# Stacking the split halves into the projection operand: DMA shape and semaphore counts

A Trainium2 kernel in raw Bass, reviewed for correctness before it was run.

## The reference

~~~python
import numpy as np
import jax
import jax.numpy as jnp
def _softmax(x, axis=-1):
    return jax.nn.softmax(x, axis=axis)
def _gelu(x):
    return jax.nn.gelu(x, approximate=True)
def _silu(x):
    return jax.nn.silu(x)
def _sigmoid(x):
    return jax.nn.sigmoid(x)
def _layernorm(x, axis=-1, eps=1e-05):
    m = jnp.mean(x, axis=axis, keepdims=True)
    v = jnp.var(x, axis=axis, keepdims=True)
    return (x - m) / jnp.sqrt(v + eps)
def _scatter_add(tgt, idx, src, axis=0):
    return tgt.at[idx].add(src)
def _segment_sum(src, seg, n):
    return jax.ops.segment_sum(src, seg, n)
kernel_name = 'mk_dlrm_tower_d1_rec_r8_107fd1'
def setup_inputs(seed: int=0):
    np.random.seed(seed)
    _w = jnp.asarray
    def _rec_inputs():
        import jax
        import jax.numpy as jnp
        _tk = jax.random.key(seed)
        dense_ctx = jax.random.normal(jax.random.fold_in(_tk, 190), (2048, 16), jnp.float32)
        ids = jnp.stack([jax.random.randint(jax.random.fold_in(_tk, 200 + f), (2048,), 0, v, jnp.int32) for f, v in enumerate([125000, 1250, 1000, 1000, 1000, 1000, 1250, 1250, 1250, 1000, 1000, 1250, 1000, 125000, 12500, 1250, 1250, 12500, 125000, 1000, 1250, 1000, 12500, 12500, 1250, 1250, 1000, 1250, 1250, 1250, 1250, 1250, 12500, 1250, 1000, 1250, 1000, 12500, 12500])], axis=1)
        tbl_0 = 0.05 * jax.random.normal(jax.random.fold_in(_tk, 500 + 0), (125000, 64), jnp.float32)
        tbl_1 = 0.05 * jax.random.normal(jax.random.fold_in(_tk, 500 + 1), (1250, 64), jnp.float32)
        tbl_2 = 0.05 * jax.random.normal(jax.random.fold_in(_tk, 500 + 2), (1000, 64), jnp.float32)
        tbl_3 = 0.05 * jax.random.normal(jax.random.fold_in(_tk, 500 + 3), (1000, 64), jnp.float32)
        tbl_4 = 0.05 * jax.random.normal(jax.random.fold_in(_tk, 500 + 4), (1000, 64), jnp.float32)
        tbl_5 = 0.05 * jax.random.normal(jax.random.fold_in(_tk, 500 + 5), (1000, 64), jnp.float32)
        tbl_6 = 0.05 * jax.random.normal(jax.random.fold_in(_tk, 500 + 6), (1250, 64), jnp.float32)
        tbl_7 = 0.05 * jax.random.normal(jax.random.fold_in(_tk, 500 + 7), (1250, 64), jnp.float32)
        tbl_8 = 0.05 * jax.random.normal(jax.random.fold_in(_tk, 500 + 8), (1250, 64), jnp.float32)
        tbl_9 = 0.05 * jax.random.normal(jax.random.fold_in(_tk, 500 + 9), (1000, 64), jnp.float32)
        tbl_10 = 0.05 * jax.random.normal(jax.random.fold_in(_tk, 500 + 10), (1000, 64), jnp.float32)
        tbl_11 = 0.05 * jax.random.normal(jax.random.fold_in(_tk, 500 + 11), (1250, 64), jnp.float32)
        tbl_12 = 0.05 * jax.random.normal(jax.random.fold_in(_tk, 500 + 12), (1000, 64), jnp.float32)
        tbl_13 = 0.05 * jax.random.normal(jax.random.fold_in(_tk, 500 + 13), (125000, 64), jnp.float32)
        tbl_14 = 0.05 * jax.random.normal(jax.random.fold_in(_tk, 500 + 14), (12500, 64), jnp.float32)
        tbl_15 = 0.05 * jax.random.normal(jax.random.fold_in(_tk, 500 + 15), (1250, 64), jnp.float32)
        tbl_16 = 0.05 * jax.random.normal(jax.random.fold_in(_tk, 500 + 16), (1250, 64), jnp.float32)
        tbl_17 = 0.05 * jax.random.normal(jax.random.fold_in(_tk, 500 + 17), (12500, 64), jnp.float32)
        tbl_18 = 0.05 * jax.random.normal(jax.random.fold_in(_tk, 500 + 18), (125000, 64), jnp.float32)
        tbl_19 = 0.05 * jax.random.normal(jax.random.fold_in(_tk, 500 + 19), (1000, 64), jnp.float32)
        tbl_20 = 0.05 * jax.random.normal(jax.random.fold_in(_tk, 500 + 20), (1250, 64), jnp.float32)
        tbl_21 = 0.05 * jax.random.normal(jax.random.fold_in(_tk, 500 + 21), (1000, 64), jnp.float32)
        tbl_22 = 0.05 * jax.random.normal(jax.random.fold_in(_tk, 500 + 22), (12500, 64), jnp.float32)
        tbl_23 = 0.05 * jax.random.normal(jax.random.fold_in(_tk, 500 + 23), (12500, 64), jnp.float32)
        tbl_24 = 0.05 * jax.random.normal(jax.random.fold_in(_tk, 500 + 24), (1250, 64), jnp.float32)
        tbl_25 = 0.05 * jax.random.normal(jax.random.fold_in(_tk, 500 + 25), (1250, 64), jnp.float32)
        tbl_26 = 0.05 * jax.random.normal(jax.random.fold_in(_tk, 500 + 26), (1000, 64), jnp.float32)
        tbl_27 = 0.05 * jax.random.normal(jax.random.fold_in(_tk, 500 + 27), (1250, 64), jnp.float32)
        tbl_28 = 0.05 * jax.random.normal(jax.random.fold_in(_tk, 500 + 28), (1250, 64), jnp.float32)
        tbl_29 = 0.05 * jax.random.normal(jax.random.fold_in(_tk, 500 + 29), (1250, 64), jnp.float32)
        tbl_30 = 0.05 * jax.random.normal(jax.random.fold_in(_tk, 500 + 30), (1250, 64), jnp.float32)
        tbl_31 = 0.05 * jax.random.normal(jax.random.fold_in(_tk, 500 + 31), (1250, 64), jnp.float32)
        tbl_32 = 0.05 * jax.random.normal(jax.random.fold_in(_tk, 500 + 32), (12500, 64), jnp.float32)
        tbl_33 = 0.05 * jax.random.normal(jax.random.fold_in(_tk, 500 + 33), (1250, 64), jnp.float32)
        tbl_34 = 0.05 * jax.random.normal(jax.random.fold_in(_tk, 500 + 34), (1000, 64), jnp.float32)
        tbl_35 = 0.05 * jax.random.normal(jax.random.fold_in(_tk, 500 + 35), (1250, 64), jnp.float32)
        tbl_36 = 0.05 * jax.random.normal(jax.random.fold_in(_tk, 500 + 36), (1000, 64), jnp.float32)
        tbl_37 = 0.05 * jax.random.normal(jax.random.fold_in(_tk, 500 + 37), (12500, 64), jnp.float32)
        tbl_38 = 0.05 * jax.random.normal(jax.random.fold_in(_tk, 500 + 38), (12500, 64), jnp.float32)
        _rk = jax.random.fold_in(_tk, 7)
        W_top1 = 0.0833333 * jax.random.normal(jax.random.fold_in(_tk, 801), (144, 512), jnp.float32)
        W_top2 = 0.0441942 * jax.random.normal(jax.random.fold_in(_tk, 802), (512, 256), jnp.float32)
        W_top3 = 0.0625 * jax.random.normal(jax.random.fold_in(_tk, 803), (256, 1), jnp.float32)
        b_top1 = jnp.zeros((512,), jnp.float32)
        b_top2 = jnp.zeros((256,), jnp.float32)
        return (dense_ctx, ids, tbl_0, tbl_1, tbl_2, tbl_3, tbl_4, tbl_5, tbl_6, tbl_7, tbl_8, tbl_9, tbl_10, tbl_11, tbl_12, tbl_13, tbl_14, tbl_15, tbl_16, tbl_17, tbl_18, tbl_19, tbl_20, tbl_21, tbl_22, tbl_23, tbl_24, tbl_25, tbl_26, tbl_27, tbl_28, tbl_29, tbl_30, tbl_31, tbl_32, tbl_33, tbl_34, tbl_35, tbl_36, tbl_37, tbl_38, W_top1, b_top1, W_top2, b_top2, W_top3)
    dense_ctx, ids, tbl_0, tbl_1, tbl_2, tbl_3, tbl_4, tbl_5, tbl_6, tbl_7, tbl_8, tbl_9, tbl_10, tbl_11, tbl_12, tbl_13, tbl_14, tbl_15, tbl_16, tbl_17, tbl_18, tbl_19, tbl_20, tbl_21, tbl_22, tbl_23, tbl_24, tbl_25, tbl_26, tbl_27, tbl_28, tbl_29, tbl_30, tbl_31, tbl_32, tbl_33, tbl_34, tbl_35, tbl_36, tbl_37, tbl_38, W_top1, b_top1, W_top2, b_top2, W_top3 = _rec_inputs()
    def _L0_rec_setup():
        import jax, jax.numpy as jnp
        import numpy as np
        B, F, E, UNITS = (1024, 39, 64, 128)
        key = jax.random.key(seed)
        k1, k2 = jax.random.split(key)
        embeds = jax.random.normal(k1, (B, F, E), dtype=jnp.float32)
        inner_w = jax.random.normal(k2, (UNITS, F), dtype=jnp.float32) * (2.0 / (UNITS + F)) ** 0.5
        return {'embeds': embeds, 'inner_w': inner_w}
    _L0_rec_all = _L0_rec_setup()
    _L0_rec_in = {k: v for k, v in _L0_rec_all.items() if k in ('inner_w',)}
    del _L0_rec_all
    return {'dense_ctx': dense_ctx, 'ids': ids, 'tbl_0': tbl_0, 'tbl_1': tbl_1, 'tbl_2': tbl_2, 'tbl_3': tbl_3, 'tbl_4': tbl_4, 'tbl_5': tbl_5, 'tbl_6': tbl_6, 'tbl_7': tbl_7, 'tbl_8': tbl_8, 'tbl_9': tbl_9, 'tbl_10': tbl_10, 'tbl_11': tbl_11, 'tbl_12': tbl_12, 'tbl_13': tbl_13, 'tbl_14': tbl_14, 'tbl_15': tbl_15, 'tbl_16': tbl_16, 'tbl_17': tbl_17, 'tbl_18': tbl_18, 'tbl_19': tbl_19, 'tbl_20': tbl_20, 'tbl_21': tbl_21, 'tbl_22': tbl_22, 'tbl_23': tbl_23, 'tbl_24': tbl_24, 'tbl_25': tbl_25, 'tbl_26': tbl_26, 'tbl_27': tbl_27, 'tbl_28': tbl_28, 'tbl_29': tbl_29, 'tbl_30': tbl_30, 'tbl_31': tbl_31, 'tbl_32': tbl_32, 'tbl_33': tbl_33, 'tbl_34': tbl_34, 'tbl_35': tbl_35, 'tbl_36': tbl_36, 'tbl_37': tbl_37, 'tbl_38': tbl_38, 'W_top1': W_top1, 'b_top1': b_top1, 'W_top2': W_top2, 'b_top2': b_top2, 'W_top3': W_top3, 'L0_rec_inner_w': _L0_rec_in['inner_w']}
def reference(dense_ctx, ids, tbl_0, tbl_1, tbl_2, tbl_3, tbl_4, tbl_5, tbl_6, tbl_7, tbl_8, tbl_9, tbl_10, tbl_11, tbl_12, tbl_13, tbl_14, tbl_15, tbl_16, tbl_17, tbl_18, tbl_19, tbl_20, tbl_21, tbl_22, tbl_23, tbl_24, tbl_25, tbl_26, tbl_27, tbl_28, tbl_29, tbl_30, tbl_31, tbl_32, tbl_33, tbl_34, tbl_35, tbl_36, tbl_37, tbl_38, W_top1, b_top1, W_top2, b_top2, W_top3, L0_rec_inner_w):
    import jax
    import jax.numpy as jnp
    def _L0_rec_ref(embeds, inner_w):
        import jax, jax.numpy as jnp
        import numpy as np
        B, F, E, UNITS = (1024, 39, 64, 128)
        delta = jnp.einsum('uf,bfe->bue', inner_w, embeds)
        lp = jnp.sum(delta * delta, axis=-1)
        return lp
    e = jnp.stack([tbl_0[ids[:, 0]], tbl_1[ids[:, 1]], tbl_2[ids[:, 2]], tbl_3[ids[:, 3]], tbl_4[ids[:, 4]], tbl_5[ids[:, 5]], tbl_6[ids[:, 6]], tbl_7[ids[:, 7]], tbl_8[ids[:, 8]], tbl_9[ids[:, 9]], tbl_10[ids[:, 10]], tbl_11[ids[:, 11]], tbl_12[ids[:, 12]], tbl_13[ids[:, 13]], tbl_14[ids[:, 14]], tbl_15[ids[:, 15]], tbl_16[ids[:, 16]], tbl_17[ids[:, 17]], tbl_18[ids[:, 18]], tbl_19[ids[:, 19]], tbl_20[ids[:, 20]], tbl_21[ids[:, 21]], tbl_22[ids[:, 22]], tbl_23[ids[:, 23]], tbl_24[ids[:, 24]], tbl_25[ids[:, 25]], tbl_26[ids[:, 26]], tbl_27[ids[:, 27]], tbl_28[ids[:, 28]], tbl_29[ids[:, 29]], tbl_30[ids[:, 30]], tbl_31[ids[:, 31]], tbl_32[ids[:, 32]], tbl_33[ids[:, 33]], tbl_34[ids[:, 34]], tbl_35[ids[:, 35]], tbl_36[ids[:, 36]], tbl_37[ids[:, 37]], tbl_38[ids[:, 38]]], axis=1)
    z = _L0_rec_ref(e, L0_rec_inner_w)
    z = z.reshape(z.shape[0], -1)
    h = jnp.concatenate([z, dense_ctx], axis=1)
    h = jnp.maximum(h @ W_top1 + b_top1, 0.0)
    h = jnp.maximum(h @ W_top2 + b_top2, 0.0)
    y = h @ W_top3
    return y
_drawn_inputs = setup_inputs
def setup_inputs(seed=0):
    import zlib
    import numpy as np
    out = dict(_drawn_inputs(seed))
    spreads = {'b_top1': (0.0, 0.344), 'b_top2': (0.0, 0.1)}
    factors = {'tbl_0': 7.667,
     'tbl_1': 6.316,
     'tbl_2': 7.191,
     'tbl_3': 8.0,
     'tbl_4': 6.245,
     'tbl_5': 7.473,
     'tbl_6': 6.799,
     'tbl_7': 6.71,
     'tbl_8': 6.822,
     'tbl_9': 7.213,
     'tbl_10': 6.627,
     'tbl_11': 7.554,
     'tbl_12': 7.503,
     'tbl_13': 8.0,
     'tbl_14': 7.05,
     'tbl_15': 6.046,
     'tbl_16': 6.225,
     'tbl_17': 7.23,
     'tbl_18': 6.545,
     'tbl_19': 8.0,
     'tbl_20': 6.564,
     'tbl_21': 7.459,
     'tbl_22': 6.405,
     'tbl_23': 6.855,
     'tbl_24': 6.506,
     'tbl_25': 7.432,
     'tbl_26': 6.481,
     'tbl_27': 5.987,
     'tbl_28': 7.94,
     'tbl_29': 6.66,
     'tbl_30': 8.0,
     'tbl_31': 6.829,
     'tbl_32': 7.129,
     'tbl_33': 6.942,
     'tbl_34': 6.631,
     'tbl_35': 7.569,
     'tbl_36': 6.833,
     'tbl_37': 7.87,
     'tbl_38': 7.973}
    for name, (base, spread) in spreads.items():
        noise = np.random.default_rng([zlib.crc32(name.encode()), seed]).standard_normal(out[name].shape)
        drawn = base * np.exp(spread * noise) if base else spread * noise
        out[name] = jnp.asarray(drawn.astype(out[name].dtype))
    for name, factor in factors.items():
        out[name] = (out[name] * factor).astype(out[name].dtype)
    return out
~~~

## The kernel before

This version passed the check below.

~~~python
from contextlib import ExitStack
import concourse.bass as bass
import numpy as np
from concourse import mybir
F32 = mybir.dt.float32
BF16 = mybir.dt.bfloat16
F16 = mybir.dt.float16
F32R = mybir.dt.float32r
I32 = mybir.dt.int32
ALU = mybir.AluOpType
ACT = mybir.ActivationFunctionType
AX = mybir.AxisListType
P = 128
B, F, E, U = 2048, 39, 64, 128
D, H1, H2 = 16, 512, 256
TB = 128
NB = 2 * TB
STEPS = B // NB
KP = 125
WIDE = (slice(0, 112), slice(112, KP))
PAIR_CH = [8] * 6 + [10] * 3
PAIRS = len(PAIR_CH)
N_ONEHOT = 2 * PAIRS
PARTS = 3
GROUPS = [(0, 1), (2, 3), (4, 5), (6, 7), (8,)]
NG = len(GROUPS)
GROUP_OF = {k: g for g, pairs in enumerate(GROUPS) for k in pairs}
IDS_PARTS = (slice(0, 12), slice(12, N_ONEHOT))
IDS_LAST_GROUP = (2, NG - 1)
GATHERS = F - N_ONEHOT
J = 3
EG = 22
PITCH = J * EG
KT = J * F
UG = 4
UNITS = 6
WIDTH = [min(UG, EG - UG * u) for u in range(UNITS)]
ROWS_J = [J] * (UNITS - 1) + [2]
QUADS = 16
XS = 3
STACKED_BY = [3 * n * 16 for n in ROWS_J]
STACKED_IN = [sum(STACKED_BY[k::XS]) for k in range(XS)]
SQUARES = QUADS // 2
SUMS = QUADS // 4
L = 2 * QUADS
START = -6.5
JOBS = [("look", (n // 2, n % 2), -3.9 + 1.5 * n) for n in range(2 * PAIRS)]
JOBS += [("mlp", part, at) for part, at in enumerate((22.3, 23, 23.8, 24.6))]
assert len(JOBS) % 2 == 0
UNIT_AT = [QUADS * h + 3 * u for h in range(2) for u in range(UNITS)]
TURN_AT = [at - 6 for at in UNIT_AT]
HIGH_LAG = 0.3
STACK_HIGH_LAG = 0.5
STACK_TOP_LAG = 0.9
LOW_LAG = 0.5
STACK_LOW_LAG = 0.8
JOB_LAG = 0.4
FILL_LAG = 0.6
READ_LAG = -0.2
HOT_AT = [(-9.5, -8.5), (-0.5, 0.7), (4, 5), (9.5, 10.5), (15.5, 16.5)]
IDS_AT = (6, 17.5)
LOOKS = 2 * PAIRS
MLP_READS = [2, 4, 6, 7]
MLPS = MLP_READS[-1]
def mlp_jobs(s):
    for n, (kind, part, at) in enumerate(JOBS):
        if kind == "mlp":
            yield n, at - 20 if isinstance(s, int) and s == STEPS - 1 else at
def timetable(rows, s):
    steps = [(at + k * L, k, name, n) for k in (-1, 0, 1) for at, name, n in rows(s + k)
             if START <= at + k * L < START + L]
    return [step[1:] for step in sorted(steps, key=lambda step: step[0])]
def build(nc, tables, ids, ids_by_field, ids16, dense_t, w_t, w1, b1, w2, b2, w3, out):
    with ExitStack() as ctx:
        def sb(name, shape, dt):
            return ctx.enter_context(nc.sbuf_tensor(name, shape, dt))
        def pb(name, shape, dt):
            return ctx.enter_context(nc.psum_tensor(name, shape, dt))
        def sem(name):
            return ctx.enter_context(nc.semaphore(name))
        x_all = sb("x_all", [P, 4, F * PITCH], F32)
        x = [x_all[:, k, :] for k in range(4)]
        x_slots = [t.rearrange("p (f c) -> p f c", c=PITCH) for t in x]
        sq_all = sb("sq_all", [P, 2, TB * 16], F32)
        sq = [sq_all[:, k, :].rearrange("p (b e) -> p b e", e=16) for k in range(2)]
        in_x = x_all[0:KP, 2:4, :].rearrange("p k c -> p (k c)")
        in_sq = sq_all[0:KP, :, :].rearrange("p k c -> p (k c)")
        STAGE = 2 * 10 * E
        homes = [in_x[:, k * STAGE:] for k in range(4)] + [in_sq[:, k * STAGE:] for k in range(3)]
        home_of = [0, 1, 2, 3, 4, 5, 6, 4, 5]
        stage = [homes[home_of[k]][:, 0:2 * ch * E].rearrange("p (q c e) -> p q c e", q=2, c=ch)
                 for k, ch in enumerate(PAIR_CH)]
        idx = [sb(f"idx{k}", [P, F], I32) for k in range(4)]
        idh = sb("idh", [KP, N_ONEHOT, NB], F16)
        onehot = [sb("onehot0", [KP, 8 * 4 * NB], BF16), sb("onehot1", [KP, 10 * 4 * NB], BF16)]
        hot_of = [onehot[g % 2][:, 0:PAIR_CH[pairs[0]] * 2 * len(pairs) * NB]
                  .rearrange("p (c q b) -> p c q b", c=PAIR_CH[pairs[0]], b=NB) for g, pairs in enumerate(GROUPS)]
        table = [sb(f"table{k}", [KP, 2, ch, PARTS, E], BF16) for k, ch in enumerate(PAIR_CH)]
        row_no = {ch: sb(f"row_no{ch}", [KP, ch], F32) for ch in sorted(set(PAIR_CH))}
        xh = [sb(f"xh{k}", [KT, TB * UG], F32R) for k in range(2)]
        xl = [sb(f"xl{k}", [KT, TB * UG], F32R) for k in range(2)]
        xs = [sb(f"xs{k}", [KT, J, TB * UG], F32R) for k in range(XS)]
        ws_f = sb("ws_f", [KT, U], F32)
        ws = sb("ws", [KT, U], F32R)
        ident = sb("ident", [P, P], F32)
        ones = sb("ones", [P, P], F32)
        zp = sb("zp", [P, TB, SUMS], F32)
        z = [sb(f"z{k}", [P, NB], F32) for k in range(2)]
        dense_f = sb("dense_f", [P, NB], F32)
        dense = sb("dense", [P, NB], F32R)
        y = sb("y", [1, NB], F32)
        w1z = sb("w1z", [P, H1], F32)
        w1d = sb("w1d", [P, H1], F32R)
        w2s = sb("w2s", [P, H1 // P, H2], F32)
        w3s = sb("w3s", [P, H2 // P], F32)
        b1s = sb("b1s", [P, H1 // P], F32)
        b2s = sb("b2s", [P, H2 // P], F32)
        h1 = sb("h1", [P, H1 // P, NB], F32)
        w1d_f = h1[:, 0:2, :].rearrange("p k c -> p (k c)")
        h2 = sb("h2", [P, H2 // P, NB], F32)
        ids_f = onehot[1][0:N_ONEHOT, 0:2 * B].bitcast(I32)
        ids_h = h1[0:N_ONEHOT, :, :].rearrange("p k c -> p (k c)").bitcast(F16)
        delta = [pb(f"delta{k}", [P, 2, TB, UG], F32) for k in range(2)]
        turned = [pb(f"turned{k}", [P, TB * UG], F32) for k in range(2)]
        side = [pb(f"side{k}", [P, 512], F32) for k in range(2)]
        idx_in = [sem(f"idx_in{k}") for k in range(4)]
        gathered = [sem(f"gathered{k}") for k in range(4)]
        ids_raw_in = sem("ids_raw_in")
        ids_half = sem("ids_half")
        ids16_out = sem("ids16_out")
        ids_in = [sem(f"ids_in{part}") for part in range(2)]
        tables_in = [sem(f"tables_in{k}") for k in range(PAIRS)]
        ws_in = sem("ws_in")
        w1d_in = sem("w1d_in")
        dense_in = sem("dense_in")
        rest_in = sem("rest_in")
        bias_in = sem("bias_in")
        stored = sem("stored")
        pads_zero = sem("pads_zero")
        ones_set = sem("ones_set")
        dense_zero = sem("dense_zero")
        w1d_zero = sem("w1d_zero")
        ident_set = sem("ident_set")
        rows_set = sem("rows_set")
        part1 = sem("part1")
        rest1 = sem("rest1")
        part2 = sem("part2")
        split = sem("split")
        hot = sem("hot")
        looked = sem("looked")
        filled = sem("filled")
        turned_up = sem("turned_up")
        xh_ready = sem("xh_ready")
        xl_ready = sem("xl_ready")
        stacked = [sem(f"stacked{k}") for k in range(XS)]
        dense_high = sem("dense_high")
        dense_low = sem("dense_low")
        w_high = sem("w_high")
        w_low = sem("w_low")
        projected = sem("projected")
        squared = sem("squared")
        summed = sem("summed")
        z_ready = sem("z_ready")
        mlp_done = sem("mlp_done")
        mlp_read = sem("mlp_read")
        out_row = out.rearrange("b o -> o b")
        at_units = lambda s: s * 2 * UNITS
        at_quads = lambda s: s * 2 * QUADS
        at_looks = lambda s: (s + 1) * LOOKS
        at_groups = lambda s: (s + 1) * NG
        at_mlps = lambda s: (s - 1) * 4
        at_reads = lambda s: (s - 1) * MLPS
        def in_range(s, first=0, last=STEPS - 1):
            return not isinstance(s, int) or first <= s <= last
        def wait(eng, semaphore, value):
            if not isinstance(value, int) or value > 0:
                eng.wait_ge(semaphore, value)
        def wait_stacked(eng, s, h, u):
            if u < 0:
                u += UNITS
                h -= 1
            if isinstance(s, int) and 2 * s + h < 0:
                return
            eng.wait_ge(stacked[u % XS], (s * 2 + h) * STACKED_IN[u % XS] + sum(STACKED_BY[u % XS:u + 1:XS]))
        def wait_projected(eng, s, h, u):
            if u < 0:
                u += UNITS
                h -= 1
            if isinstance(s, int) and 2 * s + h < 0:
                return
            eng.wait_ge(projected, at_quads(s) + QUADS * h + min(3 * u + 3, QUADS))
        def supersteps(eng, step, first, last):
            assert (last - first) % 2 == 1
            with eng.Fori(0, (last - first + 1) // 2) as i:
                for k in range(2):
                    step(i * 2 + (first + k), (first + k) % 2)
        with nc.Block() as block:
            @block.sync
            def _(sp):
                def load_idx(s, k):
                    sp.dma_start(idx[k][:, :], ids[bass.ds((s * 2 + k % 2) * TB, TB), :]).then_inc(idx_in[k], 16)
                def load_ids(s, part):
                    fields = IDS_PARTS[part]
                    src = ids16[bass.ds(s, 1), fields, :].rearrange("s f b -> (s f b)")
                    for rows in WIDE:
                        sp.dma_start(idh[rows, fields, :].rearrange("p f b -> p (f b)"),
                                     src.partition_broadcast(rows.stop - rows.start)).then_inc(ids_in[part], 16)
                def load_dense(s):
                    for i in range(4):
                        sp.dma_start(dense_f[32 * i:32 * i + D, :], dense_t[:, bass.ds((s - 1) * NB, NB)]).then_inc(dense_in, 16)
                def stack_high(s, h, u):
                    sp.wait_ge(xh_ready, at_units(s) + UNITS * h + u + 1)
                    sp.nop(nofuse=True)
                    wait_projected(sp, s, h, u - XS)
                    w = TB * WIDTH[u]
                    for j in range(ROWS_J[u]):
                        sp.dma_start(xs[u % XS][F:2 * F, j, 0:w].bitcast(F32), xh[u % 2][j:KT:J, 0:w].bitcast(F32)).then_inc(stacked[u % XS], 16)
                def stack_low(s, h, u):
                    sp.wait_ge(xl_ready, at_units(s) + UNITS * h + u + 1)
                    w = TB * WIDTH[u]
                    for j in range(ROWS_J[u]):
                        sp.dma_start(xs[u % XS][2 * F:3 * F, j, 0:w].bitcast(F32), xl[u % 2][j:KT:J, 0:w].bitcast(F32)).then_inc(stacked[u % XS], 16)
                load_idx(0, 0)
                load_idx(0, 1)
                for k, ch in enumerate(PAIR_CH):
                    if k >= 7:
                        sp.wait_ge(split, k - 3 + 1)
                    for q in range(2):
                        for rows in WIDE:
                            sp.dma_start(stage[k][rows, q, :, :], tables[2 * k + q].rearrange("(p c) e -> p c e", c=ch)[rows, :, :]).then_inc(tables_in[k], 16)
                    if k == 3:
                        for i in range(3):
                            sp.dma_start(ws_f[F * i:F * i + F, :], w_t).then_inc(ws_in, 16)
                load_idx(1, 2)
                load_idx(1, 3)
                sp.wait_ge(hot, 3)
                load_ids(1, 0)
                sp.wait_ge(w1d_zero, 1)
                for i in range(4):
                    sp.dma_start(w1d_f[32 * i:32 * i + D, :], w1[P:P + D, :]).then_inc(w1d_in, 16)
                sp.wait_ge(hot, NG)
                load_ids(1, 1)
                sp.dma_start(w1z[:, :], w1[0:P, :]).then_inc(rest_in, 16)
                sp.dma_start(w2s[:, :, :], w2.rearrange("(k p) n -> p k n", p=P)).then_inc(rest_in, 16)
                with nc.allow_non_contiguous_dma(reason="small vectors, once"):
                    sp.dma_start(w3s[:, :], w3.rearrange("(k p) o -> p (k o)", p=P)).then_inc(rest_in, 16)
                    sp.dma_start(b1s[:, :], b1.rearrange("(k p) -> p k", p=P)).then_inc(bias_in, 16)
                    sp.dma_start(b2s[:, :], b2.rearrange("(k p) -> p k", p=P)).then_inc(bias_in, 16)
                def rows(s):
                    todo = []
                    if in_range(s):
                        todo += [(at + STACK_HIGH_LAG, "stack high", U) for U, at in enumerate(TURN_AT)]
                        todo += [(at + STACK_LOW_LAG, "stack low", U) for U, at in enumerate(TURN_AT)]
                    if in_range(s, last=STEPS - 3):
                        todo += [(QUADS * h - 5, "idx", h) for h in range(2)]
                        todo += [(IDS_AT[part], "ids", part) for part in range(2)]
                    if in_range(s, first=1, last=STEPS):
                        todo += [(-6.4, "dense", 0)]
                    return todo
                def step(s, p):
                    for k, name, n in timetable(rows, s):
                        if name == "stack high":
                            stack_high(s + k, n // UNITS, n % UNITS)
                        elif name == "stack low":
                            stack_low(s + k, n // UNITS, n % UNITS)
                        elif name == "idx":
                            slot = 2 * ((p + k) % 2) + n
                            sp.wait_ge(gathered[slot], (s + k - (p + k) % 2 + 2) * (8 * GATHERS))
                            sp.nop(nofuse=True)
                            load_idx(s + k + 2, slot)
                        elif name == "ids":
                            sp.wait_ge(hot, at_groups(s + k) + IDS_LAST_GROUP[n] + 1)
                            sp.nop(nofuse=True)
                            load_ids(s + k + 2, n)
                        else:
                            wait(sp, dense_low, s + k - 1)
                            sp.nop(nofuse=True)
                            load_dense(s + k)
                sp.wait_ge(dense_zero, 1)
                step(0, 0)
                step(1, 1)
                supersteps(sp, step, 2, STEPS - 3)
                step(STEPS - 2, 0)
                step(STEPS - 1, 1)
                step(STEPS, 0)
                sp.wait_ge(stored, 16 * STEPS)
            @block.gpsimd
            def _(pool):
                def gather(s, p, first=False):
                    for h in range(2):
                        k = 2 * p + h
                        if not first:
                            pool.wait_ge(turned_up, at_units(s - 2) + UNITS * (h + 1))
                        pool.wait_ge(idx_in[k], 16 if first else s * 8 + (16 - 8 * p))
                        if not first:
                            pool.nop(nofuse=True)
                        for f in range(N_ONEHOT, F):
                            pool.indirect_dma_start(
                                x_slots[k][:, f, 0:E], None, tables[f],
                                bass.IndirectOffsetOnAxis(idx[k][:, f:f + 1], 0),
                            ).then_inc(gathered[k], 16)
                for ch, rows in row_no.items():
                    pool.iota(rows[:, :], [[1, ch]], base=0, channel_multiplier=ch,
                              allow_small_or_imprecise_dtypes=True).then_inc(rows_set, 1)
                pool.wait_ge(ones_set, 1)
                pool.affine_select(ident[:, :], ones[:, :], [[-1, P]], ALU.is_equal, 0.0,
                                   base=0, channel_multiplier=1).then_inc(ident_set, 1)
                gather(0, 0, first=True)
                pool.wait_ge(split, 4)
                pool.wait_ge(ids16_out, 16)
                gather(1, 1, first=True)
                supersteps(pool, gather, 2, STEPS - 1)
            @block.tensor
            def _(pe):
                def free_bank(s, n):
                    known = isinstance(s, int)
                    for back in range(3):
                        for m in reversed(range(n if back == 0 else len(JOBS))):
                            kind, what = JOBS[m][:2]
                            there = not known or (s - back >= 1 if kind == "mlp" else -1 <= s - back < STEPS - 1)
                            if m % 2 == n % 2 and there:
                                if kind == "look":
                                    pe.wait_ge(filled, at_looks(s - back) + 2 * what[0] + what[1] + 1)
                                else:
                                    pe.wait_ge(mlp_read, at_reads(s - back) + MLP_READS[what])
                                return
                def look_up(s, n, k, h):
                    free_bank(s, n)
                    g = GROUP_OF[k]
                    if h == 0:
                        pe.wait_ge(hot, at_groups(s) + g + 1)
                    if isinstance(s, int) and s == -1 and h == 0:
                        pe.wait_ge(split, k + 1)
                    for q in range(2):
                        for c in range(PAIR_CH[k]):
                            mm = pe.matmul(side[n % 2][:, q * PARTS * E:(q + 1) * PARTS * E],
                                           hot_of[g][:, c, 2 * (k - GROUPS[g][0]) + q, h * TB:(h + 1) * TB],
                                           table[k][:, q, c, :, :].rearrange("p r e -> p (r e)"),
                                           start=c == 0, stop=c == PAIR_CH[k] - 1)
                    mm.then_inc(looked, 1)
                def mlp(s, n, part, p):
                    if part == 0:
                        pe.wait_ge(z_ready, 2 * s)
                        pe.wait_ge(dense_low, s)
                    free_bank(s, n)
                    bank = side[n % 2]
                    if part < 2:
                        for m in range(2):
                            cols = slice((2 * part + m) * P, (2 * part + m + 1) * P)
                            o = bank[:, m * NB:(m + 1) * NB]
                            pe.matmul(o, w1z[:, cols], z[1 - p][:, :], start=True, stop=False)
                            mm = pe.matmul(o, w1d[:, cols], dense[:, :], start=False, stop=True)
                    elif part == 2:
                        for m in range(2):
                            for k in range(H1 // P):
                                if m == 0:
                                    pe.wait_ge(mlp_read, at_reads(s) + k + 1)
                                mm = pe.matmul(bank[:, m * NB:(m + 1) * NB], w2s[:, k, m * P:(m + 1) * P],
                                               h1[:, k, :], start=k == 0, stop=k == H1 // P - 1)
                    else:
                        for k in range(H2 // P):
                            pe.wait_ge(mlp_read, at_reads(s) + MLP_READS[1] + k + 1)
                            mm = pe.matmul(bank[0:1, 0:NB], w3s[:, k:k + 1], h2[:, k, :],
                                           start=k == 0, stop=k == H2 // P - 1)
                    mm.then_inc(mlp_done, 1)
                def transpose(s, h, u, p):
                    k = 2 * p + h
                    if u == 0:
                        pe.wait_ge(gathered[k], (s - p + 2) * (8 * GATHERS))
                        pe.wait_ge(filled, at_looks(s) + h - 1)
                    wait(pe, xl_ready, at_units(s) + UNITS * h + u - 1)
                    o = turned[u % 2][0:KT, 0:TB * WIDTH[u]].rearrange("p (b g) -> p b g", g=WIDTH[u])
                    for g in range(WIDTH[u]):
                        e0 = UG * u + g
                        mm = pe.transpose(o[:, :, g], x[k][:, e0:e0 + EG * (KT - 1) + 1:EG], ident[:, :])
                    mm.then_inc(turned_up, 1)
                def project(s, h, n):
                    u = min(n // 3, UNITS - 1)
                    if n % 3 == 0:
                        wait_stacked(pe, s, h, u)
                    if n % 2 == 0:
                        wait(pe, squared, (s * 2 + h) * SQUARES + n // 2 - 1)
                    o = delta[n // 2 % 2][:, n % 2, :, :]
                    if n < QUADS - 1:
                        mm = pe.matmul(o.rearrange("p b g -> p (b g)"), ws[:, :], xs[u % XS][:, n % 3, :], start=True, stop=True)
                    else:
                        for j in range(2):
                            mm = pe.matmul(o[:, :, 2 * j:2 * j + 2], ws[:, :],
                                           xs[u % XS][:, j, 0:2 * TB].rearrange("p (b g) -> p b g", g=2), start=True, stop=True)
                    mm.then_inc(projected, 1)
                def rows(s):
                    todo = []
                    if in_range(s):
                        todo += [(at, "transpose", U) for U, at in enumerate(TURN_AT)]
                        todo += [(n, "project", n) for n in range(2 * QUADS)]
                    if in_range(s, last=STEPS - 2):
                        todo += [(at + JOB_LAG, "look up", n) for n, (kind, _, at) in enumerate(JOBS) if kind == "look"]
                    if in_range(s, first=1, last=STEPS):
                        todo += [(at + JOB_LAG, "mlp", n) for n, at in mlp_jobs(s)]
                    return todo
                def step(s, p):
                    for k, name, n in timetable(rows, s):
                        if name == "transpose":
                            transpose(s + k, n // UNITS, n % UNITS, (p + k) % 2)
                        elif name == "project":
                            project(s + k, n // QUADS, n % QUADS)
                        elif name == "look up":
                            look_up(s + k, n, *JOBS[n][1])
                        else:
                            mlp(s + k, n, JOBS[n][1], (p + k) % 2)
                pe.wait_ge(ident_set, 1)
                for n, (kind, what, _) in enumerate(JOBS):
                    if kind == "look":
                        look_up(-1, n, *what)
                pe.wait_ge(pads_zero, 2)
                pe.wait_ge(w_low, 1)
                step(0, 0)
                pe.wait_ge(pads_zero, 4)
                pe.wait_ge(w_low, 3)
                pe.wait_ge(rest_in, 16 * 3)
                step(1, 1)
                supersteps(pe, step, 2, STEPS - 3)
                step(STEPS - 2, 0)
                step(STEPS - 1, 1)
                step(STEPS, 0)
            @block.scalar
            def _(act):
                def high_half(s, h, u):
                    act.wait_ge(turned_up, at_units(s) + UNITS * h + u + 1)
                    wait_stacked(act, s, h, u - 2)
                    w = TB * WIDTH[u]
                    act.activation(xh[u % 2][:, 0:w], turned[u % 2][0:KT, 0:w], ACT.Copy).then_inc(xh_ready, 1)
                def stack_top(s, h, u):
                    act.wait_ge(xh_ready, at_units(s) + UNITS * h + u + 1)
                    wait_projected(act, s, h, u - XS)
                    w = TB * WIDTH[u]
                    for j in range(ROWS_J[u]):
                        act.dma_start(xs[u % XS][0:F, j, 0:w].bitcast(F32), xh[u % 2][j:KT:J, 0:w].bitcast(F32)).then_inc(stacked[u % XS], 16)
                def square(s, h, m):
                    act.wait_ge(projected, at_quads(s) + QUADS * h + 2 * m + 2)
                    if m % 2 == 0:
                        wait(act, summed, (s * 2 + h) * SUMS + m // 2 - 1)
                    to = sq[m // 2 % 2][:, :, 8 * (m % 2):8 * (m % 2) + 8].rearrange("p b (q g) -> p q b g", g=UG)
                    act.activation(to, delta[m % 2][:, :, :, :], ACT.Square).then_inc(squared, 1)
                def read_mlp(s, n, part, p):
                    act.wait_ge(mlp_done, at_mlps(s) + part + 1)
                    bank = side[n % 2]
                    if part < 3:
                        to, bias = ((h1, b1s), (h1, b1s), (h2, b2s))[part]
                        for m in range(2):
                            k = 2 * part + m if part < 2 else m
                            act.activation(to[:, k, :], bank[:, m * NB:(m + 1) * NB], ACT.Relu,
                                           bias=bias[:, k:k + 1]).then_inc(mlp_read, 1)
                    else:
                        wait(act, stored, 16 * (s - 1))
                        act.activation(y[:, :], bank[0:1, 0:NB], ACT.Copy).then_inc(mlp_read, 1)
                        act.wait_ge(mlp_read, at_reads(s) + MLPS)
                        act.dma_start(out_row[:, bass.ds((s - 1) * NB, NB)], y[:, :]).then_inc(stored, 16)
                def split_dense(s):
                    act.wait_ge(dense_in, 64 * s)
                    wait(act, mlp_done, at_mlps(s - 1) + 2)
                    act.activation(dense[:, :], dense_f[:, :], ACT.Copy).then_inc(dense_high, 1)
                def rows(s):
                    todo = []
                    if in_range(s):
                        todo += [(at + HIGH_LAG, "high half", U) for U, at in enumerate(TURN_AT)]
                        todo += [(at + STACK_TOP_LAG, "stack top", U) for U, at in enumerate(TURN_AT)]
                        todo += [(2 * m + 1.3, "square", m) for m in range(2 * SQUARES)]
                    if in_range(s, first=1, last=STEPS):
                        todo += [(at + JOB_LAG + READ_LAG, "read mlp", n) for n, at in mlp_jobs(s)]
                        todo += [(-5.2, "dense", 0)]
                    return todo
                def step(s, p):
                    for k, name, n in timetable(rows, s):
                        if name == "high half":
                            high_half(s + k, n // UNITS, n % UNITS)
                        elif name == "stack top":
                            stack_top(s + k, n // UNITS, n % UNITS)
                        elif name == "square":
                            square(s + k, n // SQUARES, n % SQUARES)
                        elif name == "read mlp":
                            read_mlp(s + k, n, JOBS[n][1], (p + k) % 2)
                        else:
                            split_dense(s + k)
                act.dma_start(ids_f, ids_by_field).then_inc(ids_raw_in, 16)
                act.wait_ge(ids_raw_in, 16)
                act.activation(ids_h, ids_f, ACT.Copy).then_inc(ids_half, 1)
                act.wait_ge(ids_half, 1)
                act.dma_start(ids16.rearrange("s f b -> f s b"), ids_h.rearrange("f (s b) -> f s b", b=NB)).then_inc(ids16_out, 16)
                act.wait_ge(ids16_out, 16)
                for part, fields in enumerate(IDS_PARTS):
                    src = ids16[0:1, fields, :].rearrange("s f b -> (s f b)")
                    for rows_ in WIDE:
                        act.dma_start(idh[rows_, fields, :].rearrange("p f b -> p (f b)"),
                                      src.partition_broadcast(rows_.stop - rows_.start)).then_inc(ids_in[part], 16)
                for k in range(PAIRS + 1):
                    if k < PAIRS:
                        act.wait_ge(tables_in[k], 2 * 16 * len(WIDE))
                        act.activation(table[k][:, :, :, 0, :], stage[k], ACT.Copy).then_inc(part1, 1)
                    if k:
                        act.wait_ge(rest1, k)
                        act.activation(table[k - 1][:, :, :, 1, :], stage[k - 1], ACT.Copy).then_inc(part2, 1)
                    if k == 5:
                        act.wait_ge(ws_in, 48)
                        act.activation(ws[:, :], ws_f[:, :], ACT.Copy).then_inc(w_high, 1)
                act.wait_ge(w1d_in, 64)
                act.activation(w1d[:, :], w1d_f, ACT.Copy).then_inc(w_high, 1)
                step(0, 0)
                act.wait_ge(bias_in, 32)
                step(1, 1)
                supersteps(act, step, 2, STEPS - 3)
                step(STEPS - 2, 0)
                step(STEPS - 1, 1)
                step(STEPS, 0)
            @block.vector
            def _(dve):
                def make_hot(s, g, part):
                    pairs = GROUPS[g]
                    ch = PAIR_CH[pairs[0]]
                    if part == 0:
                        dve.wait_ge(ids_in[g >= 3], (s + 2) * (16 * len(WIDE)))
                        if g >= 2:
                            dve.wait_ge(looked, at_looks(s) + 2 * GROUPS[g - 2][-1] + 2)
                        elif not (isinstance(s, int) and s == -1):
                            dve.wait_ge(looked, at_looks(s - 1) + 2 * GROUPS[4 if g == 0 else 3][-1] + 2)
                    for c in range(part * ch // 2, (part + 1) * ch // 2):
                        ins = dve.tensor_scalar(hot_of[g][:, c, :, :], idh[:, 2 * pairs[0]:2 * pairs[-1] + 2, :],
                                                row_no[ch][:, c:c + 1], None, ALU.is_equal)
                    if part == 1:
                        ins.then_inc(hot, 1)
                def low_half(s, h, u):
                    dve.wait_ge(xh_ready, at_units(s) + UNITS * h + u + 1)
                    w = TB * WIDTH[u]
                    dve.tensor_tensor(xl[u % 2][:, 0:w], turned[u % 2][0:KT, 0:w], xh[u % 2][:, 0:w].bitcast(F32),
                                      ALU.subtract).then_inc(xl_ready, 1)
                def fill(s, n, k, h, p):
                    dve.wait_ge(looked, at_looks(s) + 2 * k + h + 1)
                    parts = side[n % 2][:, 0:2 * PARTS * E].rearrange("p (q r e) -> p q e r", q=2, r=PARTS)
                    dve.tensor_reduce(x_slots[2 * p + h][:, 2 * k:2 * k + 2, 0:E], parts, AX.X, ALU.add).then_inc(filled, 1)
                def add_up(s, h, r, p):
                    dve.wait_ge(squared, (s * 2 + h) * SQUARES + 2 * r + 2)
                    if r == 0:
                        wait(dve, z_ready, 2 * s + h)
                    dve.tensor_reduce(zp[:, :, r], sq[r % 2], AX.X, ALU.add).then_inc(summed, 1)
                    if r == SUMS - 1:
                        dve.wait_ge(summed, (s * 2 + h) * SUMS + SUMS)
                        dve.tensor_reduce(z[p][:, h * TB:(h + 1) * TB], zp[:, :, :], AX.X, ALU.add).then_inc(z_ready, 1)
                def split_dense(s):
                    dve.wait_ge(dense_high, s)
                    dve.tensor_tensor(dense[64:P, :], dense_f[64:P, :], dense[64:P, :].bitcast(F32), ALU.subtract).then_inc(dense_low, 1)
                def rows(s):
                    todo = []
                    if in_range(s):
                        todo += [(at + LOW_LAG, "low half", U) for U, at in enumerate(TURN_AT)]
                        todo += [(4 * r + 3.8, "add up", r) for r in range(2 * SUMS)]
                    if in_range(s, last=STEPS - 2):
                        todo += [(at + FILL_LAG, "fill", n) for n, (kind, _, at) in enumerate(JOBS) if kind == "look"]
                        todo += [(at, "hot", (g, part)) for g in range(1, NG) for part, at in enumerate(HOT_AT[g])]
                    if in_range(s, last=STEPS - 3):
                        todo += [(L + at, "hot first", part) for part, at in enumerate(HOT_AT[0])]
                    if in_range(s, first=1, last=STEPS):
                        todo += [(-4.7, "dense", 0)]
                    return todo
                def step(s, p):
                    for k, name, n in timetable(rows, s):
                        if name == "low half":
                            low_half(s + k, n // UNITS, n % UNITS)
                        elif name == "add up":
                            add_up(s + k, n // SUMS, n % SUMS, (p + k) % 2)
                        elif name == "fill":
                            fill(s + k, n, *JOBS[n][1], (p + k + 1) % 2)
                        elif name == "hot":
                            make_hot(s + k, *n)
                        elif name == "hot first":
                            make_hot(s + k + 1, 0, n)
                        else:
                            split_dense(s + k)
                dve.memset(ones[:, :], 1.0).then_inc(ones_set, 1)
                dve.memset(dense_f[:, :], 0.0).then_inc(dense_zero, 1)
                for t in x_slots[0:2]:
                    dve.memset(t[:, :, E:PITCH], 0.0).then_inc(pads_zero, 1)
                dve.wait_ge(rows_set, len(row_no))
                make_hot(-1, 0, 0)
                make_hot(-1, 0, 1)
                dve.wait_ge(ids16_out, 16)
                dve.memset(w1d_f, 0.0).then_inc(w1d_zero, 1)
                def fill_first(pair):
                    for n, (kind, what, _) in enumerate(JOBS):
                        if kind == "look" and what[0] == pair:
                            fill(-1, n, *what, 0)
                for k in range(PAIRS + 1):
                    if k < PAIRS:
                        dve.wait_ge(part1, k + 1)
                        dve.tensor_tensor(stage[k], stage[k], table[k][:, :, :, 0, :], ALU.subtract).then_inc(rest1, 1)
                    if k:
                        dve.wait_ge(part2, k)
                        dve.tensor_tensor(table[k - 1][:, :, :, 2, :], stage[k - 1], table[k - 1][:, :, :, 1, :],
                                          ALU.subtract).then_inc(split, 1)
                    if k == 6:
                        dve.wait_ge(w_high, 1)
                        dve.tensor_tensor(ws[0:F, :], ws_f[0:F, :], ws[0:F, :].bitcast(F32), ALU.subtract).then_inc(w_low, 1)
                    if k >= 2:
                        fill_first(k - 2)
                    if k in (1, 3, 5, 7):
                        for part in range(2):
                            make_hot(-1, (k + 1) // 2, part)
                fill_first(PAIRS - 1)
                for t in x_slots[2:4]:
                    dve.memset(t[:, :, E:PITCH], 0.0).then_inc(pads_zero, 1)
                make_hot(0, 0, 0)
                make_hot(0, 0, 1)
                dve.wait_ge(w_high, 2)
                for i in (1, 3):
                    dve.tensor_tensor(w1d[32 * i:32 * i + D, :], w1d_f[32 * i:32 * i + D, :],
                                      w1d[32 * i:32 * i + D, :].bitcast(F32), ALU.subtract).then_inc(w_low, 1)
                step(0, 0)
                step(1, 1)
                supersteps(dve, step, 2, STEPS - 3)
                step(STEPS - 2, 0)
                step(STEPS - 1, 1)
                step(STEPS, 0)
def kernel(**inputs):
    import concourse.bacc as bacc
    from concourse.bass_utils import run_bass_kernel_spmd as run
    nc = bacc.Bacc("TRN2", target_bir_lowering=False, num_devices=1, dynamic_dma_scratch_size=8192)
    arrays = {}
    def put(name, a):
        a = np.ascontiguousarray(a)
        arrays[name] = a
        return nc.dram_tensor(name, a.shape, mybir.dt.from_np(a.dtype), kind="ExternalInput").ap()
    small = []
    for ch in PAIR_CH:
        small += [f for f in range(F) if inputs[f"tbl_{f}"].shape[0] == KP * ch and f not in small][:2]
    slots = small + [f for f in range(F) if f not in small]
    ids = np.asarray(inputs["ids"])
    tables = [put(f"tbl_{f}", inputs[f"tbl_{f}"]) for f in slots]
    args = [
        put("ids", ids[:, slots]),
        put("ids_by_field", ids[:, small].T),
        nc.dram_tensor("ids16", (STEPS, N_ONEHOT, NB), F16, kind="Internal").ap(),
        put("dense_t", np.asarray(inputs["dense_ctx"]).T),
        put("w_t", np.asarray(inputs["L0_rec_inner_w"])[:, slots].T),
    ]
    args += [put(n, inputs[n]) for n in ("W_top1", "b_top1", "W_top2", "b_top2", "W_top3")]
    out = nc.dram_tensor("out", (B, 1), F32, kind="ExternalOutput").ap()
    build(nc, tables, *args, out)
    r = run(nc, [arrays], core_ids=[0])
    return r.results[0]["out"]
~~~

## The change

The projection needs its right operand as three 39-row bands (high, high, low), with the three column blocks of each field side by side in one partition. The transposed halves hold those blocks in adjacent partitions, row 3f+j. The change moves each band with one DMA that reads all 117 rows and writes 39 partitions by three blocks, in place of three DMAs with a partition stride of three. The per-unit semaphore totals are reduced to match, so the sync and scalar queues issue about a third as many stacking DMAs.

~~~diff
--- before.py
+++ after.py
@@ -37,9 +37,9 @@
 WIDTH = [min(UG, EG - UG * u) for u in range(UNITS)]
 ROWS_J = [J] * (UNITS - 1) + [2]
 QUADS = 16
 XS = 3
-STACKED_BY = [3 * n * 16 for n in ROWS_J]
+STACKED_BY = [3 * 16] * UNITS
 STACKED_IN = [sum(STACKED_BY[k::XS]) for k in range(XS)]
 SQUARES = QUADS // 2
 SUMS = QUADS // 4
 L = 2 * QUADS
@@ -212,15 +212,15 @@
                     sp.wait_ge(xh_ready, at_units(s) + UNITS * h + u + 1)
                     sp.nop(nofuse=True)
                     wait_projected(sp, s, h, u - XS)
                     w = TB * WIDTH[u]
-                    for j in range(ROWS_J[u]):
-                        sp.dma_start(xs[u % XS][F:2 * F, j, 0:w].bitcast(F32), xh[u % 2][j:KT:J, 0:w].bitcast(F32)).then_inc(stacked[u % XS], 16)
+                    sp.dma_start(xs[u % XS][F:2 * F, :, 0:w].bitcast(F32),
+                                 xh[u % 2][:, 0:w].bitcast(F32)).then_inc(stacked[u % XS], 16)
                 def stack_low(s, h, u):
                     sp.wait_ge(xl_ready, at_units(s) + UNITS * h + u + 1)
                     w = TB * WIDTH[u]
-                    for j in range(ROWS_J[u]):
-                        sp.dma_start(xs[u % XS][2 * F:3 * F, j, 0:w].bitcast(F32), xl[u % 2][j:KT:J, 0:w].bitcast(F32)).then_inc(stacked[u % XS], 16)
+                    sp.dma_start(xs[u % XS][2 * F:3 * F, :, 0:w].bitcast(F32),
+                                 xl[u % 2][:, 0:w].bitcast(F32)).then_inc(stacked[u % XS], 16)
                 load_idx(0, 0)
                 load_idx(0, 1)
                 for k, ch in enumerate(PAIR_CH):
                     if k >= 7:
@@ -433,10 +433,10 @@
                 def stack_top(s, h, u):
                     act.wait_ge(xh_ready, at_units(s) + UNITS * h + u + 1)
                     wait_projected(act, s, h, u - XS)
                     w = TB * WIDTH[u]
-                    for j in range(ROWS_J[u]):
-                        act.dma_start(xs[u % XS][0:F, j, 0:w].bitcast(F32), xh[u % 2][j:KT:J, 0:w].bitcast(F32)).then_inc(stacked[u % XS], 16)
+                    act.dma_start(xs[u % XS][0:F, :, 0:w].bitcast(F32),
+                                  xh[u % 2][:, 0:w].bitcast(F32)).then_inc(stacked[u % XS], 16)
                 def square(s, h, m):
                     act.wait_ge(projected, at_quads(s) + QUADS * h + 2 * m + 2)
                     if m % 2 == 0:
                         wait(act, summed, (s * 2 + h) * SUMS + m // 2 - 1)
~~~

## The check

The check is the build for the chip, then a run in the instruction-level simulator with its race detector on. The run must end, and the outputs must be finite and agree with the reference within bounds. The ways it can end:

A. it passes
B. a data race: two accesses to the same memory (SBUF, PSUM or DRAM) that nothing orders, a PSUM bank conflict among them
C. a semaphore race: a wait that different increments can meet, or an increment or clear that is not ordered with a wait and can change what the wait sees
D. deadlock or hang: instructions wait on each other for ever, whether the build finds the cycle, the simulator stops, or the run times out
E. NaN or inf turns up in an output or on the way
F. wrong values: finite, but they differ from the reference by more than the check allows
G. a read of memory that was never written or still holds another tile's data, or an access out of bounds
H. the build refuses the kernel: no space, an operand or instruction that the hardware rules do not allow, or a check of the builder such as low-precision accumulation
I. the chip stops the program with an error

## The review, before the run

**Layout.** The old code set `xs[F+f, j, c]` from `xh[j:KT:J]`, that is, from source row 3f+j. The new source `xh[u % 2][:, 0:w]` walks rows 0..116. The destination `[F:2 * F, :, 0:w]` walks (f, j, c). In flat order, element (3f+j, c) meets (f, j, c), so the mapping is unchanged. Both sides hold 117·w elements.

**DMA form.** This is the place that deserves the least trust. The two sides have different shapes, [39, 3, w] against [117, w], while every other plain DMA in this kernel appears to be arranged to match. A builder that demands equal shapes would refuse it.

If the builder instead rewrote the source as [39, 3, w], a later dim would step partitions. The Trainium skill (DMA: Bandwidth & Descriptors) says that form mis-addresses. As written, neither side does this: partitions come from dim 0, and j steps 512 elements inside a partition.

The same page says the engine count is the largest k ≤ 16 dividing both sides' slowest dims. That implies the two dims may differ. For 39 and 117, k is 13. Descriptor counts are tiny.

**Semaphore counts.** Each unit now has three DMAs (top from scalar, high and low from sync), each adding 16. `STACKED_BY = [3 * 16] * UNITS` gives 48, and `STACKED_IN` is 96 for every k.
- For s=0, h=0, u=2 waits for 48 and u=5 for 96; for h=1, u=2 waits for 144.
- The last unit waits for 15·96+96 = 1536, which is the total that arrives.
- Unit 5 no longer differs, and all three of its sites issue exactly one DMA.
- All waits go through `wait_stacked`, so no stale constant remains.

**Early increments on a shared semaphore.** Unit u+3 uses the same `stacked` entry as unit u. Its DMAs need `xh_ready` for u+3. The scalar engine reaches that only after `high_half(u+2)` has waited for unit u. They also sit behind `wait_projected(..., u - XS)`. No later unit can fill an earlier count.

**Reuse of xs.** The extra write is block j=2 of unit 5, columns 0:256 of `xs[2]`. The last reader of that block is project n=8 of unit 2. `wait_projected` for u-3=2 asks for min(9, 16) = 9 projections, so n=8 is done. `stack_low` has no such wait, but it follows `stack_high` on the same queue.

The next writer is unit 2 of the following half. It waits for all 16 projections, and n=15 first waited for all of unit 5's DMAs. Write after write is therefore ordered too.

**Reuse of xh and xl.** `wait_stacked(act, s, h, u - 2)` covers all three DMAs of the earlier user, including its low one. `low_half` runs after `xh_ready` of the same unit, so it inherits that order. For u=0 and u=1 the index wraps to units 4 and 5 of the previous half. Those map to entries 1 and 2, each with a count of 96 inside its half.

**Uninitialised reads.** Unit 5 now also reads the j=2 rows of `xh[1]` and `xl[1]`. `high_half` and `low_half` write all 117 rows for columns 0:256. Their source columns, e = 64 and 65, are the pads, which are zeroed under `pads_zero`. No matmul reads the copied block, because n=15 uses only j in 0, 1.

**Dtype and bounds.** Both sides are bitcast to F32, so there is no cast on these queues. Columns stay within 512, and the bands end at 3F = 117.

**Deadlock.** There are no new waits, and the issue order on each queue is the same. With `STACKED_BY` reduced to match, fewer DMAs cannot create a cycle.

**Numerics.** The same bits are moved to the same operands.

Only the builder's view of unequal shapes stays open, and the documented behaviour of the DMA hardware favours acceptance.

Chances: A 74%, B 4%, C 2%, D 2%, E 1%, F 4%, G 1%, H 11%, I 1%.

Forecast: A

## The result

The version passed the check. It also gave the right result on a Trainium2 chip.

## Which parts matter

Each of these was run through the same check:

- the change without its part at lines 216 to 217 (from `for j in range(ROWS_J[u]):`) of the kernel before: failed with a semaphore race ("SemaphoreRace: PE (I-1953) waits for semaphore $144 stacked0 >= 48, which can be met by Activation (I-4858) (incremented it to 16), SP (I-116) (incremented it to 32), SP (I-117) (incremented it to 48) and also by SP (I-117) (incremented it to 48), SP (I-118) (incremented it to 64), SP (I-120) (incremented it to 80): on hardware the wait may pass after either.")
- the change without its part at lines 221 to 222 (from `for j in range(ROWS_J[u]):`) of the kernel before: failed with a semaphore race ("SemaphoreRace: PE (I-1953) waits for semaphore $144 stacked0 >= 48, which can be met by Activation (I-4858) (incremented it to 16), SP (I-116) (incremented it to 32), SP (I-118) (incremented it to 48) and also by SP (I-118) (incremented it to 48), SP (I-119) (incremented it to 64), SP (I-120) (incremented it to 80): on hardware the wait may pass after either.")
- the change without its part at lines 437 to 438 (from `for j in range(ROWS_J[u]):`) of the kernel before: failed with a semaphore race ("SemaphoreRace: PE (I-1821) waits for semaphore $144 stacked0 >= 48, which can be met by Activation (I-4726) (incremented it to 16), SP (I-116) (incremented it to 32), Activation (I-4727) (incremented it to 48) and also by Activation (I-4727) (incremented it to 48), Activation (I-4728) (incremented it to 64), SP (I-118) (incremented it to 80): on hardware the wait may pass after either.")

## Why

The source is read in partition order, 0 to 116. `xs[u % XS][F:2 * F, :, 0:w]` is written in the order field, block, column. Source row 3f+j therefore lands at field f, block j, as `xh[u % 2][j:KT:J, 0:w]` did before. Both sides hold 117·w elements. The builder accepted the shapes [39, 3, w] and [117, w], and the values were right in the simulator and on the chip. How the builder lowered the pair is not shown.

**Counts.** A unit is stacked by three DMAs: one in `stack_top`, one in `stack_high`, one in `stack_low`. `STACKED_BY = [3 * 16] * UNITS` gives 48, exactly all of them. A target below the total of the DMAs in flight could be met by different subsets of them.

The three runs decide this. Putting the loop of three back at any one site makes five DMAs for a three-block unit. Each tool message lists five increments, reaching 80, against `stacked0 >= 48`. In each, PE's wait can be met by two different sets, and the detector reports a semaphore race. The table has to match what the three sites issue.

Keeping the old table with the new DMAs was not run. By the code, ACT would run `high_half` for unit 2 before `high_half` for unit 3. The first waits for unit 0 at 3·3·16 = 144, but only 48 arrive from unit 0. The next increments on that semaphore come from unit 3, whose DMAs wait for `xh_ready` from the later `high_half`. That would hang.

**Two units on one semaphore.** Units u and u+3 share an entry. `wait_stacked(act, s, h, u - 2)` in `high_half` makes ACT wait for all of unit u before it writes `xh` for unit u+2, and so before unit u+3. Unit u+3's DMAs need its `xh_ready`, so none can fill unit u's count. A wait at u - 3 would still keep this order, but `high_half` for unit u+2 could then overwrite `xh[u % 2]` before unit u's DMAs have read it; not run.

**New writes by unit 5.** The old loops skipped block 2 for this unit; the new DMAs write columns 0 to 255 of block 2 in `xs[2]`.
- The last reader of that block is project n=8 of unit 2. `wait_projected(sp, s, h, u - XS)` with u=5 asks for min(9, 16) = 9 projections, so n=8 is done. `stack_top` has the same wait, and `stack_low` follows `stack_high` on the SP queue.
- The next writer is unit 2 of the following half, which waits for all 16 projections. The sixteenth, n=15, first waits for unit 5's three DMAs.

**Reads by unit 5.** The block-2 rows of `xh` and `xl` come from elements 22·2+20 and 22·2+21, that is 64 and 65. These are the pads zeroed under `pads_zero`. `high_half` and `low_half` write all 117 rows, so nothing unwritten is read. The n=15 matmuls use `for j in range(2)` and never read the copied block.

**Reuse of xh and xl.** The wait for unit u-2 covers its low DMA too. `low_half` follows `xh_ready` of its own unit and inherits that order.

**Not settled.** No timing is shown, so nothing says whether fewer DMAs made the kernel faster. The parts were left out one at a time; other combinations were not run.

## On a chip

The version also gave the right result on a Trainium2 chip, so the unequal DMA shapes and the counts hold there for that run. The number of runs, the inputs used and the speed are not shown. That a wait below the full total would be unsafe on a chip, because up to 16 engines finish independently, rests on the Trainium skill (DMA: Bandwidth & Descriptors).

## The review in hindsight

The forecast was right. The deciding step was the count: "Each unit now has three DMAs (top from scalar, high and low from sync), each adding 16", followed by the check that all waits go through `wait_stacked`. The three runs confirm it, since restoring the loop at any one site breaks the match.

The review also saw that unit 5 now writes a block it used to skip, and closed that with min(9, 16) = 9 and n=8. The copied block comes from zeroed pads and is never used by a matmul, which it also said.

One step was weak. It ended with "the documented behaviour of the DMA hardware favours acceptance". How the chip picks engines says little about whether a builder requires equal shapes. No plain DMA of the kernel before showed an unequal pair being accepted, so the 11% left on H was a fair way to hold that doubt, and only the run closed it.

## What to carry to other kernels

When several DMAs are merged into one, change the number of increments and every count derived from it together, at every issuing site. A wait on a semaphore shared by several DMAs in flight that nothing orders must ask for the total of all of them that can have been issued by then; the three runs with one site left behind each failed as a semaphore race. When the merged transfer also covers a region that the loop used to skip, find that region's last reader and next writer, and check that its source has been written.
